# A change to a kernel

A Trainium2 kernel in raw Bass. Each change is traced through the code before it is run; then its result is given, and at the end why.

## The inputs

From the reference program:

~~~python
kernel_name = 'mk_vit_tower_d2_tok_img256_r4_3d72ec'
~~~

The reference program's inputs, by name, type and shape:

~~~text
x: float32 [64, 1, 64, 64]
L0_tok_W: float32 [64, 64]
L0_tok_b: float32 [64]
L0_attn_w_qkv: float32 [64, 192]
L0_attn_b_qkv: float32 [192]
L0_attn_w_proj: float32 [64, 64]
L0_attn_b_proj: float32 [64]
L0_attn_rel_pos_bias: float32 [8, 127]
L0_ffn_W_gat: float32 [64, 16]
L0_ffn_att_src: float32 [4, 4]
L0_ffn_att_dst: float32 [4, 4]
L0_ffn_b_gat: float32 [16]
L0_ffn_ln_gamma: float32 [16]
L0_ffn_ln_beta: float32 [16]
L0_ffn_W1: float32 [4, 64, 128]
L0_ffn_b1: float32 [4, 128]
L0_ffn_W2: float32 [4, 128, 64]
L0_ffn_b2: float32 [4, 64]
L0_ffn_edge_index: int32 [2, 262144]
L1_attn_Wq: float32 [64, 64]
L1_attn_bq: float32 [64]
L1_attn_Wk: float32 [64, 64]
L1_attn_bk: float32 [64]
L1_attn_Wv: float32 [64, 64]
L1_attn_bv: float32 [64]
L1_attn_Wl: float32 [64, 64]
L1_attn_bl: float32 [64]
L1_attn_gamma: float32 [64]
L1_attn_beta: float32 [64]
L1_ffn_gamma: float32 [64]
L1_ffn_beta: float32 [64]
L1_ffn_Wr: float32 [64, 8]
L1_ffn_br: float32 [8]
L1_ffn_W1: float32 [8, 64, 128]
L1_ffn_b1: float32 [8, 128]
L1_ffn_W2: float32 [8, 128, 64]
L1_ffn_b2: float32 [8, 64]
~~~

## The kernel

This version passes the check below. Parts that the changes do not touch are left out, as marked.

~~~python
import itertools
import math
from contextlib import ExitStack
import concourse.bass as bass
from concourse import mybir
F32 = mybir.dt.float32
BF16 = mybir.dt.bfloat16
F16 = mybir.dt.float16
I32 = mybir.dt.int32
ALU = mybir.AluOpType
ACT = mybir.ActivationFunctionType
AX = mybir.AxisListType
P = 128
D = 64
# ... lines 15 to 17 left out
TILES = M // P
# ... lines 19 to 21 left out
E0, E1 = 4, 8
# ... lines 23 to 26 left out
GCH = 8
# ... lines 28 to 37 left out
RCH = 9
RCHUNKS = TILES // 2
# ... lines 40 to 43 left out
def reach(j):
    share = 16384 / P / TILES
    first, last = GCH * j, GCH * j + GCH
# ... lines 47 to 55 left out
NSRC = GH * GE + GH
# ... lines 57 to 65 left out
def bc(ap, n):
    return ap.unsqueeze(len(ap.shape)).broadcast_to([*ap.shape, n])
# ... lines 68 to 76 left out
class Memory:
    def __init__(self, nc, ctx):
        self.nc, self.ctx = nc, ctx
    def sb(self, name, shape, dt=F32):
        return self.ctx.enter_context(self.nc.sbuf_tensor(name, shape, dt))
    def ps(self, name, shape, dt=F32):
        return self.ctx.enter_context(self.nc.psum_tensor(name, shape, dt))
    def sem(self, name):
        return self.ctx.enter_context(self.nc.semaphore(name))
class Stage:
# ... lines 87 to 90 left out
        self.sb, self.ps = m.sb, m.ps
    def sem(self, name):
        self.signals.append(self.nc.alloc_semaphore(name=name))
        return self.signals[-1]
# ... lines 95 to 110 left out
    k.ident = mem.sb("ident", [P, P])
# ... lines 112 to 122 left out
    k.w2 = [mem.sb("moe0_w2", [HID, E0, D]), mem.sb("moe1_w2", [HID, E1, D])]
    k.b2_cols, k.b1_1 = mem.sb("moe1_b2_cols", [P, E1]), mem.sb("moe1_b1_cols", [HID, E1])
    k.pick = mem.sb("pick", [12 * E1, E1 // 2, 4, P], BF16)
    k.pick_small = mem.sb("pick_small", [12 * E1, E1 // 2, 4, 2])
    k.fold = mem.sb("fold", [P, D])
    k.b2_0 = mem.sb("moe0_b2_cols", [P, E0 // 2])
# ... lines 129 to 175 left out
def tokenize(nc, mem, a, k, h, xT_all, edges, lists, loads):
# ... lines 177 to 190 left out
        mem.sem(x) for x in ("constants_filled", "weights_padded", "xT_padded", "constants_selected",
                             "headmask_made", "pick_made", "patch_ones"))
    weight_turned, weight_ready, bias_turned, folds = (
        mem.sem(x) for x in ("wtok_turned", "wtok_ready", "window_bias_turned", "folds_made"))
    cut, turned, copied, mapped, saved = (
# ... lines 196 to 198 left out
        def _(sp):
            sp.dma_start(xrow[0][:], rows[0:P, :]).then_inc(loaded[0], 16)
            sp.dma_start(weight_rows[:], a["L0_tok_W"]).then_inc(weight_loaded, 16)
            sp.dma_start(k.wtok[D:D + 1, :], a["L0_tok_b"].rearrange("(a n) -> a n", a=1)).then_inc(weight_loaded, 16)
            edges.load(sp, a["L0_ffn_edge_index"])
            for c in range(1, n):
                sp.dma_start(xrow[c][:], rows[c * P:(c + 1) * P, :]).then_inc(loaded[c], 16)
            sp.dma_start(bias_rows[:], bass.AP(a["L0_attn_rel_pos_bias"].tensor, 0,
                                               [[1, WIN], [2 * WIN - 1, NH], [1, WIN]])).then_inc(bias_loaded, 16)
            sp.wait_ge(padded, 1)
            with nc.allow_non_contiguous_dma(reason="bias columns"):
                for dst, src in loads:
                    sp.dma_start(dst, src).then_inc(constants_loaded, 16)
            sp.wait_ge(constants_loaded, 16 * len(loads))
# ... lines 213 to 273 left out
        def _(act):
            for c in range(n):
                act.wait_ge(turned, c + 1)
                if c > 1:
                    act.wait_ge(mapped, c - 1)
                act.activation(xT[c % 2][0:D, :].rearrange("k (s j) -> k s j", j=8),
                               pT[c % 2][:].rearrange("k j s -> k s j"), ACT.Copy).then_inc(copied, 1)
            act.wait_ge(bias_turned, 1)
            act.activation(k.relbias[:], bias_ps[:], ACT.Copy)
# ... lines 283 to 313 left out
def normalize(nc, mem, k, h, xn, xT, call, projections, weight=None, out=None, affine=None,
              beside=None, halves=None, offset=None):
    s, xc, sq, xs, pT, pj = k.ln_s, xn, k.big, k.ln_xs, k.ln_pT, k.ln_pj
    step, centered, squared, summed, rooted, inverted, scaled, turned, evacuated, mapped, saved = k.ln_sems
# ... lines 318 to 360 left out
        def _(pool):
            for c in range(n):
                pool.wait_ge(inverted, groups + c // 2 + 1)
                if c > 1:
                    pool.wait_ge(turned, chunks + c - 1)
                part = slice(4 * c, 4 * c + 4)
                pool.tensor_tensor(xs[c % 2][:], xc[:, part, :], bc(s[:, 4, part], D), ALU.mult)\
                    .then_inc(scaled, 1)
        @block.scalar
        def _(act):
            def evacuate(c):
                act.wait_ge(turned, chunks + c + 1)
                x = xT[0:D, c * 512:(c + 1) * 512] if halves is None else halves[:, c * 256:(c + 1) * 256]
                if affine is None:
                    ins = act.activation(x, pT[c % 2][:], ACT.Copy)
                else:
                    ins = act.activation(x, pT[c % 2][:], ACT.Identity, bias=affine[:, 1:2], scale=affine[:, 0:1])
                ins.then_inc(evacuated, 1)
            for g in range(G + 3):
                if g < G:
                    part = slice(8 * g, 8 * g + 8)
                    act.wait_ge(centered, groups + g + 1)
                    act.activation(sq[:, part, :], xc[:, part, :], ACT.Square).then_inc(squared, 1)
                if 0 < g <= G:
                    part = slice(8 * g - 8, 8 * g)
                    act.wait_ge(summed, groups + g)
                    act.activation(s[:, 3, part], s[:, 2, part], ACT.Sqrt, bias=k.eps[:, 0:1], scale=1.0 / D)\
                       .then_inc(rooted, 1)
                if g > 2:
                    evacuate(2 * g - 6)
                    evacuate(2 * g - 5)
# ... lines 392 to 419 left out
def window_attention(nc, mem, k, xT, h, edges, lists):
# ... lines 421 to 440 left out
     proj_done, added, zeroed, ones) = (mem.sem("wa_" + x) for x in names)
    n = TILES
    OW = 2 * (HD + 1)
    with nc.Block() as block:
        @block.sync
        def _(sp):
            edges.store_lo(sp)
        @block.gpsimd
        def _(pool):
            def keys(c, b, first):
                pool.wait_ge(qk_ready, c + 1)
                if not first:
                    pool.wait_ge(scores_done, c - 1)
                pool.tensor_tensor(kbd[b][:], bc_at(qk[b][:, 1, :], 1, NH),
                                   bc(k.headmask[:, 0, :], WIN), ALU.mult).then_inc(kbd_ready, 1)
            for b in range(2):
                keys(b, b, True)
            with pool.Fori(1, n // 2) as i:
                for b in range(2):
                    keys(2 * i + b, b, False)
        @block.tensor
        def _(pe):
# ... lines 463 to 489 left out
            def turn(c, b, first):
                pe.wait_ge(exp_done, c + 1)
                if not first:
                    pe.wait_ge(probsT_ready, c - 1)
                for g in range(NH // 2):
                    ins = pe.transpose(t_ps[b][:, g, :], pr[b][:, 2 * g:2 * g + 2, :], k.ident[:])
                ins.then_inc(probs_turned, 1)
# ... lines 497 to 539 left out
        def _(act):
# ... lines 541 to 562 left out
            def turned(c, b, first):
# ... lines 564 to 593 left out
        def _(dve):
            def bias(c, b, first):
# ... lines 596 to 602 left out
            def scale(c, b, first):
# ... lines 604 to 611 left out
            def add(c, b):
                dve.wait_ge(proj_done, c + 1)
                dve.tensor_tensor(h[:, bass.ds(c, 1), :].rearrange("p a d -> p (a d)"),
                                  h[:, bass.ds(c, 1), :].rearrange("p a d -> p (a d)"),
                                  o_ps[b][:, 256:256 + D], ALU.add).then_inc(added, 1)
# ... lines 617 to 636 left out
class EdgeLists:
# ... lines 638 to 642 left out
        self.keys, self.other = mem.sb("edge_keys", [P, EC]), mem.sb("edge_other", [P, EC])
        self.lasts = self.scratch[:, 2 * EC:3 * EC]
        self.rest = self.scratch[:, 3 * EC:3 * EC + REST]
# ... lines 646 to 650 left out
        self.counts, self.before = mem.sb("found_counts", [P, TILES]), mem.sb("found_before", [P, TILES])
# ... lines 652 to 669 left out
        self.done = 0
        self.now = -1
    def load(self, sp, edges):
        edges = edges.rearrange("a (p c) -> a p c", p=P)
# ... lines 674 to 693 left out
    def constants(self, pool):
# ... lines 695 to 710 left out
        pool.tensor_copy(self.iota_rep[:], bc(self.iota16[:], 2)).then_inc(self.filled, 1)
    def after(self, dve, ins):
        ins.then_inc(self.step, 1)
        self.done += 1
        dve.wait_ge(self.step, self.done)
    def halve(self, dve, source, low, high):
        n = source.shape[1] // 2
        dve.tensor_tensor(low, source[:, 0:n], source[:, n:2 * n], ALU.min).then_inc(self.step, 1)
# ... lines 719 to 723 left out
    def form(self, dve, k):
        A, B, L = self.keys[:], self.other[:], self.lasts
        rest = self.rest
# ... lines 727 to 847 left out
        turned = self.bank[:, 0:2 * P].rearrange("p (x q) -> p x q", x=2)
        dve.wait_ge(self.turned, 1)
        dve.tensor_copy(self.loT[:, 0, :], turned[:, 0]).then_inc(self.turned_out, 1)
        dve.tensor_copy(self.loT[0:SC - P, 1, :], turned[0:SC - P, 1]).then_inc(self.turned_out, 1)
# ... lines 852 to 872 left out
    def split(self, dve, part, digits):
# ... lines 874 to 879 left out
    def multiply(self, pe, c, k):
# ... lines 881 to 900 left out
        if c == TURN_STEP + 2:
            pe.wait_ge(self.decoded, 1)
            pe.transpose(self.bank[:, 0:P], self.slot_lo[:, 0:P], k.ident[:])
            pe.transpose(self.bank[0:SC - P, P:2 * P], self.slot_lo[:, P:SC], k.ident[:]).then_inc(self.turned, 1)
# ... lines 905 to 912 left out
    def find_more(self, dve):
# ... lines 914 to 922 left out
        rest = self.rest
        with dve.Fori(0, trips) as i:
            eight = self.eight[:]
            dve.max(eight, rest).then_inc(self.found_more, 1)
            dve.wait_ge(self.found_more, 3 * i + 1)
            dve.sem_inc(self.passed, 1)
            dve.match_replace(rest, eight, rest, 0.0).then_inc(self.found_more, 1)
            dve.tensor_copy(self.more[:, bass.ts(i, 8)], eight).then_inc(self.found_more, 1)
            dve.wait_ge(self.found_more, 3 * i + 3)
def graph_router(nc, mem, a, k, hg, edges, lists, xT, ys, gates):
# ... lines 933 to 936 left out
    last, counts = mem.sb("last_row", [P, NSRC]), mem.sb("last_counts", [P, TILES])
# ... lines 938 to 946 left out
    step = mem.sem("nodes_step")
    src_ready, dst_ready, max_ready, top_ready, table_ready, nobody_ready = (
        mem.sem(x) for x in ("src_rows_ready", "dst_rows_ready", "src_max_ready", "src_top_ready", "dst_table_ready",
                             "nobody_ready"))
    src_stored, last_loaded, dst_stored = (
        mem.sem(x) for x in ("src_rows_stored", "last_row_loaded", "dst_rows_stored"))
    self_shift, last_shift, self_exp, last_exp = (
        mem.sem(x) for x in ("self_shifted", "last_shifted", "self_exp", "last_exp"))
# ... lines 955 to 957 left out
    loop = Stage(mem)
# ... lines 959 to 963 left out
    hs = [room[:, b * 512:(b + 1) * 512] for b in range(2)]
# ... lines 965 to 968 left out
    parts = [room[:, b * 3 * n:(b + 1) * 3 * n].rearrange("p (c s v) -> p c s v", c=RCH, s=3) for b in range(2)]
# ... lines 970 to 979 left out
    lo_row = [loop.sb(f"edge_onehot_T{b}", [P, RCH * P], BF16) for b in range(2)]
    near_row = [loop.sb(f"edge_near_T{b}", [P, NEAR * P], BF16) for b in range(2)]
# ... lines 982 to 984 left out
    xkey, xnode = loop.sb("more_key", [P, GX], I32), loop.sb("more_node", [P, GX], I32)
    xlo, xhi = loop.sb("more_lo", [P, GX], I32), loop.sb("more_hi", [P, GX], I32)
    xsi, xdi = loop.sb("more_src_index", [P, GX], I32), loop.sb("more_dst_index", [P, GX], I32)
    xgs, xgd = loop.sb("more_src_row", [P, GX, NSRC]), loop.sb("more_dst_row", [P, GX, NDST])
    xe = loop.sb("more_e", [P, 2, GX, GH])
    xval = loop.sb("more_values", [P, GX, GH, GE + 1])
    room = room[:, 2 * P:].bitcast(F32)
    xolo = room[:, 0:GX * P].rearrange("p (c q) -> p c q", c=GX)
    xohi = room[:, GX * P:GX * (P + TILES)].rearrange("p (c q) -> p c q", c=GX)
    iota16 = loop.sb("iota_bf16", [P, P], BF16)
    both = [loop.ps(f"edge_both{b}", [P, 512]) for b in range(2)]
    dst_ps = [t[:, 0:RCH * 3 * NDST].rearrange("p (c s f) -> p c s f", c=RCH, s=3) for t in both]
    sum_ps = [t[:, 256:256 + 2 * 3 * NV].rearrange("p (t s v) -> p t s v", t=2, s=3) for t in both]
    HALF = TILES // 2 * NV
# ... lines 999 to 1012 stand in the diff
    (more_step, more_keyed, more_src, more_dst, more_shifted, more_exp, more_ready, more_used) = (
        mem.sem("more_" + x) for x in ("step", "keyed", "src_gathered", "dst_gathered", "shifted", "exp", "ready",
                                       "used"))
    w1, w2 = k.w1[0], k.w2[0]
    REDUCE, MIDDLE = RCHUNKS // 2, RCHUNKS // 2 + 1
    ends = list(itertools.accumulate((2, 1, 1, 1, 1, 1, 2, 3, 0, 1, 3, 3, 3, 2, 2, 2)))
    assert ends[-1] == COUNT_CHUNKS
    counts_of = [range(a, b) for a, b in zip([0] + ends, ends)]
    with nc.Block() as block:
        @block.vector
        def _(dve):
            done = 0
            def after(ins):
                nonlocal done
                ins.then_inc(step, 1)
                done += 1
                dve.wait_ge(step, done)
            def chunk(c):
# ... lines 1031 to 1036 left out
                dve.tensor_tensor(ee[b][:, 0], src[:, :, W:NSRC], ad[b][:, :, 0:GH], ALU.add).then_inc(added, 1)
                dve.wait_ge(added, c + 1)
# ... lines 1039 to 1041 left out
                dve.tensor_tensor(ee[b][:, 0], ee[b][:, 1], ad[b][:, :, GH:NDST], ALU.subtract).then_inc(shifted, 1)
                dve.wait_ge(exp_done, c + 1)
                dve.tensor_tensor(val[b][:, :, :, 0:GE], src[:, :, 0:W].rearrange("p c (h e) -> p c h e", e=GE),
                                  bc(val[b][:, :, :, GE], GE), ALU.mult).then_inc(weighted, 1)
                dve.wait_ge(weighted, c + 1)
# ... lines 1047 to 1049 left out
                dve.tensor_copy(parts[b][:, :, 0, :], value).then_inc(first_part, 1)
                dve.wait_ge(first_part, c + 1)
                dve.tensor_tensor(left, value, parts[b][:, :, 0, :], ALU.subtract).then_inc(part_left, 1)
                dve.wait_ge(part_left, c + 1)
                dve.tensor_copy(parts[b][:, :, 1, :], left).then_inc(second_part, 1)
# ... lines 1055 to 1064 left out
            def spread(c):
# ... lines 1066 to 1080 left out
            def gather_counts():
                dve.wait_ge(counted, COUNT_CHUNKS)
                dve.wait_ge(parts_ready, RCHUNKS)
                dve.tensor_copy(grouped, count_acc).then_inc(count_grouped, 1)
            def more(i):
# ... lines 1086 to 1106 left out
                dve.tensor_tensor(xspread, bc_at(xval[:].rearrange("p c h e -> p c (h e)"), 2, TILES),
                                  bc(xohi[:], NV), ALU.mult).then_inc(more_ready, 1)
# ... lines 1109 to 1126 left out
            dve.tensor_tensor(table[:, :, 2, :], spare, table[:, :, 1, :], ALU.subtract).then_inc(table_ready, 1)
# ... lines 1128 to 1132 left out
            dve.tensor_copy(iota_twice, bc(iota16[:], 2)).then_inc(iota_ready, 1)
            after(dve.tensor_tensor(e[:, 0], dview, sview, ALU.add))
            after(dve.scalar_tensor_tensor(e[:, 1], e[:, 0], 0.2, e[:, 0], ALU.mult, ALU.max))
            dve.tensor_tensor(e[:, 0], e[:, 1], mview, ALU.subtract).then_inc(self_shift, 1)
# ... lines 1137 to 1140 left out
            dve.tensor_tensor(e[:, 1], e[:, 2], mview, ALU.subtract).then_inc(last_shift, 1)
# ... lines 1142 to 1173 left out
        def _(pool):
            def gather(c):
                b = c % 3
                if c > 2:
                    pool.wait_ge(weighted, c - 2)
# ... lines 1179 to 1205 left out
        def _(sp):
            def load_lo(c):
                if c > 1:
                    sp.wait_ge(dst_done, c - 1)
                sp.dma_start(lo_row[c % 2][:], bass.AP(edges.lo_dram.tensor, c * RCH * P, [[0, P], [1, RCH * P]]))\
                  .then_inc(lo_loaded[c % 2], 16)
            sp.wait_ge(nobody_ready, 2)
            sp.dma_start(srow_dram[M:M + 1, :], nobody[:]).then_inc(src_stored, 16)
            sp.wait_ge(src_ready, 2)
            sp.dma_start(srow_dram[0:M].rearrange("(t p) f -> p t f", p=P), srow[:]).then_inc(src_stored, 16)
            sp.wait_ge(src_stored, 32)
            sp.dma_start(last[:], bass.AP(srow_dram.tensor, (M - 1) * NSRC, [[0, P], [1, NSRC]]))\
              .then_inc(last_loaded, 16)
            sp.wait_ge(edges.lo_stored, 32)
            for c in range(2):
                load_lo(c)
            sp.wait_ge(dst_ready, 1)
            sp.dma_start(drow_dram.rearrange("(t p) f -> p t f", p=P), drow[:]).then_inc(dst_stored, 16)
            for c in range(2, RCHUNKS):
                load_lo(c)
            sp.wait_ge(dst_stored, 16)
        @block.scalar
        def _(act):
            def gelu(u):
                act.wait_ge(h_done, u + 1)
                if u > 1:
                    act.wait_ge(y_done, u // 2)
# ... lines 1233 to 1240 stand in the diff
            act.activation(from_last[:, :, :, GE], e[:, 1], ACT.Exp).then_inc(last_exp, 1)
            for c in range(RCHUNKS):
                act.wait_ge(shifted, c + 1)
                act.activation(val[c % 2][:, :, :, GE], ee[c % 2][:, 0], ACT.Exp).then_inc(exp_done, 1)
                for u in (2 * c, 2 * c + 1):
# ... lines 1246 to 1251 stand in the diff
                    with act.Fori(0, trips) as i:
# ... lines 1253 to 1258 stand in the diff
                b = c % 2
                pe.wait_ge(lo_matched, c + 1)
                if c > 1:
                    pe.wait_ge(taken, c - 1)
                near, far = (table[:, 2 * c + x].rearrange("p s f -> p (s f)") for x in range(2))
                for j in range(RCH):
                    rows, cols = dst_ps[b][:, j].rearrange("p s f -> p (s f)"), slice(j * P, (j + 1) * P)
# ... lines 1266 to 1270 left out
            def sums(c):
# ... lines 1272 to 1275 left out
                for t, first, last in ((0, 0, NEAR), (1, FAR, RCH)):
                    for j in range(first, last):
                        i = j - first
                        ins = pe.matmul(sum_ps[b][:, t].rearrange("p s v -> p (s v)"), onehot[b][t][:, i // 2, :, i % 2],
                                        parts[b][:, j].rearrange("p s v -> p (s v)"), start=j == first,
                                        stop=j == last - 1)
# ... lines 1282 to 1288 left out
                    ins = pe.matmul(count_acc[g:g + D], chi[q][:, j // 2, :, j % 2], clo[q][:, j // 2, :, j % 2], start=False, stop=False,
                                    skip_group_check=True)
                ins.then_inc(counted, 1)
            def hidden(u):
                if u > 1:
                    pe.wait_ge(gelu_done, u - 1)
                i, x = divmod(u, E0)
# ... lines 1296 to 1306 stand in the diff
            pe.wait_ge(table_ready, 1)
            fetch(0)
            for c in range(RCHUNKS):
                for u in (2 * c, 2 * c + 1):
# ... lines 1311 to 1316 stand in the diff
                for u in counts_of[c]:
                    count(u)
                if c == MIDDLE:
                    pe.wait_ge(edges.found_more, 3)
                    trips = pe.value_load(edges.limits[0:1, 1:2], min_val=1, max_val=XC // GX)
                    with pe.Fori(0, trips) as i:
                        pe.wait_ge(more_ready, i + 1)
                        for j in range(GX):
                            rows = xspread[:, j].rearrange("p t v -> p (t v)")
                            for half in range(2):
                                ins = pe.matmul(acc[:, half, 0:HALF], xolo[:, j, :],
                                                rows[:, half * HALF:(half + 1) * HALF], start=False, stop=False,
# ... lines 1329 to 1334 stand in the diff
                          skip_group_check=True)
            for part in (acc[:, 0, 0:HALF], acc[:, 1, 0:HALF], count_acc, count_sum):
                ins = pe.matmul(part, k.zero_mm[:, 0:P], k.zero_mm[:, 0:part.shape[1]], start=False, stop=True,
                                skip_group_check=True)
            ins.then_inc(finished, 1)
    loop.__exit__()
# ... lines 1341 to 1343 left out
    scores = mem.sb("router_scores", [P, TILES, E0])
    rden = mem.sb("router_rden", [P, TILES, GH])
    centered, squared, var_ready, std_ready = (
        mem.sem(f"agg_{x}") for x in ("centered", "squared", "var_ready", "std_ready"))
    fstep = mem.sem("agg_step")
    with nc.Block() as block:
        @block.vector
        def _(dve):
            done = 0
            def after(ins):
                nonlocal done
                ins.then_inc(fstep, 1)
                done += 1
                dve.wait_ge(fstep, done)
            after(dve.tensor_copy(counts[:], count_sum))
            flat = from_last[:].rearrange("p t h e -> p t (h e)")
            after(dve.tensor_tensor(flat, flat, bc(counts[:], NV), ALU.mult))
# ... lines 1361 to 1373 left out
            dve.tensor_tensor(nrm, agg, bc(st[:, 1], W), ALU.subtract).then_inc(centered, 1)
# ... lines 1375 to 1384 left out
        def _(act):
            act.wait_ge(centered, 1)
            act.activation(sq, nrm, ACT.Square).then_inc(squared, 1)
            act.wait_ge(var_ready, 1)
            act.activation(st[:, 3], st[:, 2], ACT.Sqrt, bias=k.eps[:, 0:1], scale=1.0 / W).then_inc(std_ready, 1)
# ... lines 1390 to 1392 left out
        def _(dve):
            top.shift(dve)
            for _ in top.choose(dve, slice(0, TILES)):
                pass
        @block.scalar
        def _(act):
            top.exponentials(act)
class TopTwo:
    def __init__(self, mem, lower, E, scores, gates, name):
# ... lines 1402 to 1404 left out
        self.step, self.shifted, self.exp_done = (
            mem.sem(f"{name}_choose_{x}") for x in ("step", "shifted", "exp_done"))
        self.lower, self.E, self.scores, self.gates = lower, E, scores, gates
        self.done = 0
    def after(self, dve, ins):
        ins.then_inc(self.step, 1)
        self.done += 1
        dve.wait_ge(self.step, self.done)
    def shift(self, dve):
        self.after(dve, dve.tensor_reduce(self.s[:, 0], self.scores[:], AX.X, ALU.max))
        dve.tensor_tensor(self.z[:], self.scores[:], bc(self.s[:, 0], self.E), ALU.subtract).then_inc(self.shifted, 1)
# ... lines 1416 to 1418 left out
    def choose(self, dve, tiles):
        E, scores, sel = self.E, self.scores[:, tiles], self.sel[:, tiles]
        same, ahead = self.same[:, tiles], self.ahead[:, tiles]
        others, own = bc_at(scores, 2, E), bc(scores, E)
# ... lines 1423 to 1426 left out
        self.after(dve, dve.tensor_tensor(flat, flat, bc_at(low, 1, tiles.stop - tiles.start), ALU.mult))
# ... lines 1428 to 1430 left out
        yield
        self.after(dve, dve.tensor_reduce(sel, ahead, AX.X, ALU.add))
        dve.wait_ge(self.exp_done, 1)
        self.after(dve, dve.scalar_tensor_tensor(sel, sel, 2.0, self.z[:, tiles], ALU.is_lt, ALU.mult))
        self.after(dve, dve.tensor_reduce(self.s[:, 1, tiles], sel, AX.X, ALU.add))
        self.after(dve, dve.reciprocal(self.s[:, 2, tiles], self.s[:, 1, tiles]))
# ... lines 1437 to 1528 stand in the diff
    R, G_SETS, UNITS = 3 * E, TILES // 4, TILES // 8 * E1
    rest = mem.sb("gate_rest", [P, TILES, E])
    part = [mem.sb(f"gate_part{j}", [P, TILES, E], BF16) for j in range(3)]
    parts = mem.sb("gate_parts", [P, TILES, 3, E])
    gT = [mem.sb(f"moe1_gT{b}", [4 * R, 2, P], BF16) for b in range(2)]
    pick_small = mem.sb("moe1_pick_small", [4 * R, E, 2, 2])
    pick = mem.sb("moe1_pick", [4 * R, E, 2, P], BF16)
    hs = [mem.sb(f"moe1_hidden{b}", [P, 2, 512]) for b in range(2)]
    tmp = [mem.sb(f"moe1_weighted{b}", [P, 512]) for b in range(2)]
    acc = [mem.sb(f"moe1_acc{b}", [P, 512]) for b in range(2)]
    G = [mem.sb(f"moe1_G{b}", [P, 512]) for b in range(2)]
    h_ps = [mem.ps(f"moe1_h_ps{b}", [P, 2, 512]) for b in range(2)]
    y_ps = [mem.ps(f"moe1_y_ps{b}", [P, 512]) for b in range(2)]
    G_ps, small_ps = mem.ps("moe1_G_ps", [P, 512]), mem.ps("moe1_small_ps", [P, 512])
    g_ps, f_ps = small_ps[0:4 * R, 0:2 * P].rearrange("r (s q) -> r s q", s=2), small_ps[:, 2 * P:4 * P]
    (cleared, picked, pick_ready, split, g_turned, gT_ready, spread, G_ready, h_done, gelu_done, y_done, weighted,
     added, folded, summed) = (mem.sem("moe1_" + x) for x in (
         "cleared", "picked", "pick_ready", "split", "g_turned", "gT_ready", "spread", "G_ready", "h_done",
         "gelu_done", "y_done", "weighted", "added", "folded", "summed"))
    stored = mem.sem("output_stored")
    with nc.Block() as block:
        @block.tensor
        def _(pe):
            def hidden(u):
                i, e = divmod(u, E)
                if u > 1:
                    pe.wait_ge(gelu_done, u - 1)
                for a in range(2):
                    half = slice(a * D, (a + 1) * D)
                    ins = pe.matmul(h_ps[u % 2][:, a], w1[half, e, :], x2[half, i * 512:(i + 1) * 512])
                ins.then_inc(h_done, 1)
            def output(u):
                pe.wait_ge(gelu_done, u + 1)
                if u > 1:
                    pe.wait_ge(weighted, u - 1)
                for a in range(2):
                    ins = pe.matmul(y_ps[u % 2][a * D:(a + 1) * D, :], w2[:, u % E, :], hs[u % 2][:, a])
                ins.then_inc(y_done, 1)
            def turn(i):
                pe.wait_ge(split, 8 * i + 8)
                if i > 0:
                    pe.wait_ge(gT_ready, i)
                    pe.wait_ge(summed, 2 * i - 2)
                for s in range(2):
                    x = 8 * i + 4 * s
                    ins = pe.transpose(g_ps[:, s], parts[:, x:x + 4].rearrange("p t j e -> p (t j e)"), k.ident[:])
                ins.then_inc(g_turned, 1)
            def gates_of(u):
                i, e = divmod(u, E)
                pe.wait_ge(gT_ready, i + 1)
                if u == 0:
                    pe.wait_ge(pick_ready, 1)
                if u > 0:
                    pe.wait_ge(G_ready, u)
                for q in range(4):
                    ins = pe.matmul(G_ps[:, q * P:(q + 1) * P], pick[:, e, q % 2, :], gT[i % 2][:, q // 2])
                ins.then_inc(spread, 1)
            def fold(v):
                i, s = divmod(v, 2)
                pe.wait_ge(added, E * (i + 1))
                pe.wait_ge(gT_ready, min(i + 2, UNITS // E))
                if v > 0:
                    pe.wait_ge(summed, v)
                for q in range(2):
                    x = (2 * s + q) * P
                    ins = pe.matmul(f_ps[:, q * P:(q + 1) * P], acc[i % 2][:, x:x + P], k.ident[:])
                ins.then_inc(folded, 1)
# ... lines 1596 to 1612 left out
        def _(act):
            def gelu(u):
                act.wait_ge(h_done, u + 1)
                if u > 1:
                    act.wait_ge(y_done, u - 1)
                act.activation(hs[u % 2][:], h_ps[u % 2][:], ACT.Gelu, bias=k.b1_1[:, u % E:u % E + 1])\
                   .then_inc(gelu_done, 1)
            def turned(i):
                act.wait_ge(g_turned, i + 1)
                if i > 1:
                    act.wait_ge(spread, E * (i - 1))
                act.activation(gT[i % 2][:], g_ps, ACT.Copy).then_inc(gT_ready, 1)
            def gate(u):
                act.wait_ge(spread, u + 1)
                if u > 1:
                    act.wait_ge(weighted, u - 1)
                act.activation(G[u % 2][:], G_ps[:], ACT.Copy).then_inc(G_ready, 1)
            top.exponentials(act)
            act.wait_ge(picked, 3)
            act.activation(pick[:].rearrange("r e t (a m) -> r (e t a) m", a=2),
                           bc(pick_small[:].rearrange("r e t a -> r (e t a)"), D), ACT.Copy).then_inc(pick_ready, 1)
# ... lines 1634 to 1645 left out
        def _(dve):
            def weigh(u):
                e = u % E
                dve.wait_ge(y_done, u + 1)
                dve.wait_ge(G_ready, u + 1)
                if u > 1:
                    dve.wait_ge(added, u - 1)
                dve.scalar_tensor_tensor(tmp[u % 2][:], y_ps[u % 2][:], k.b2_cols[:, e:e + 1], G[u % 2][:], ALU.add,
                                         ALU.mult).then_inc(weighted, 1)
            def total(v):
                dve.wait_ge(folded, v + 1)
                tiles = h[:, 4 * v:4 * v + 4, :].rearrange("p t d -> p (t d)")
                dve.tensor_tensor(tiles, tiles, f_ps, ALU.add).then_inc(summed, 1)
            def form_gates(i):
                tiles = slice(8 * i, 8 * i + 8)
                yield from top.choose(dve, tiles)
                source = gates[:, tiles]
                for j in range(3):
                    dve.tensor_copy(part[j][:, tiles], source).then_inc(split, 1)
                    dve.wait_ge(split, 8 * i + 3 * j + 1)
                    dve.tensor_copy(parts[:, tiles, j, :], part[j][:, tiles]).then_inc(split, 1)
                    if j < 2:
                        dve.tensor_tensor(rest[:, tiles], source, part[j][:, tiles], ALU.subtract).then_inc(split, 1)
                        source = rest[:, tiles]
                    dve.wait_ge(split, 8 * i + min(3 * j + 3, 8))
# ... lines 1671 to 1687 left out
        def _(pool):
            pool.memset(pick_small[:], 0.0).then_inc(cleared, 1)
            pool.wait_ge(cleared, 1)
            for j in range(3):
                pool.affine_select(pick_small[:], pick_small[:], [[-1, E], [-2 * R, 2], [-R, 2]], ALU.not_equal, 1.0,
                                   base=-j * E, channel_multiplier=1).then_inc(picked, 1)
                pool.wait_ge(picked, j + 1)
            for u in range(UNITS):
                i, e = divmod(u, E)
                pool.wait_ge(weighted, u + 1)
                if e == 0:
                    if i > 1:
                        pool.wait_ge(folded, 2 * i - 2)
                    pool.tensor_copy(acc[i % 2][:], tmp[u % 2][:]).then_inc(added, 1)
                else:
                    pool.wait_ge(added, u)
                    pool.tensor_tensor(acc[i % 2][:], acc[i % 2][:], tmp[u % 2][:], ALU.add).then_inc(added, 1)
        @block.sync
        def _(sp):
            tokens = out.rearrange("(t r) s d -> (r s) t d", r=2)
            for i in range(4):
                sp.wait_ge(summed, 2 * i + 2)
                tiles = slice(i * TILES // 4, (i + 1) * TILES // 4)
                sp.dma_start(tokens[:, tiles, :], h[:, tiles, :]).then_inc(stored, 16)
            sp.wait_ge(stored, 64)
def image_attention(nc, mem, k, xT, yT, stats):
# ... lines 1714 to 1729 left out
    (x_ready, qk_done, v_done, qk_ready, v_ready, scores_done, max_done, shifted, exp_done, sum_done, rsum_done,
     probs_done, turned, probsT_ready, o_done, oT_ready, y_done, y_saved, counted, ones, xs_zeroed, oT_zeroed) = (
         mem.sem("ia_" + x) for x in names)
# ... lines 1733 to 1743 left out
    with nc.Block() as block:
        @block.gpsimd
        def _(pool):
            def take(c, b, first):
                if not first:
                    pool.wait_ge(v_done, c - 1)
                pool.tensor_copy(xs[b][0:D + 1].rearrange("d a r s -> d (a r s)"), xT[:, bass.ts(c, 512)])\
                    .then_inc(x_ready, 1)
            def normal(c, b, first):
                pool.wait_ge(rsum_done, c + 1)
                if not first:
                    pool.wait_ge(turned, c - 1)
                pool.tensor_tensor(pr[b][:], ex[b][:], bc(rs[b][:], WIN), ALU.mult).then_inc(probs_done, 1)
            def step(c, b, first):
                if has(c, 2):
                    take(c + 2, b, False)
                if has(c, 1):
                    normal(c + 1, 1 - b, isinstance(c, int) and c == 0)
            for b in range(2):
                pool.memset(xs[b][D:P], 0.0).then_inc(xs_zeroed, 1)
            pool.wait_ge(xs_zeroed, 2)
            take(0, 0, True)
            take(1, 1, True)
            normal(0, 0, True)
            steps(pool, step)
        @block.tensor
        def _(pe):
# ... lines 1771 to 1780 left out
            def values_in(c, b, first):
                if not first:
                    pe.wait_ge(y_saved, c - 1)
# ... lines 1784 to 1802 left out
            def turn(c, b, first):
                pe.wait_ge(probs_done, c + 1)
                if not first:
                    pe.wait_ge(probsT_ready, c - 1)
                pe.sem_inc(k.pe_passed, 1)
                for p in range(4):
                    ins = pe.transpose(t_ps[b][:, p, :], pr[b][:, p, :], k.ident[:])
                ins.then_inc(turned, 1)
# ... lines 1811 to 1818 left out
            def project(c, b):
                pe.wait_ge(oT_ready, c + 1)
                pe.sem_inc(k.pe_passed, 1)
                pe.matmul(v_ps[b][:], k.wl1[:, 3, :], oT[b][:]).then_inc(y_done, 1)
# ... lines 1823 to 1842 left out
        def _(act):
# ... lines 1844 to 1849 left out
            def values_in(c, b, first):
# ... lines 1851 to 1853 left out
                act.activation(v[b][:].rearrange("s w d -> s (w d)"), v_ps[b][:], ACT.Copy).then_inc(v_ready, 1)
            def exps(c, b, first):
# ... lines 1856 to 1858 left out
                act.activation(ex[b][:], sc[b][:], ACT.Exp, scale=1.0 / D).then_inc(exp_done, 1)
            def turn(c, b, first):
                act.wait_ge(turned, c + 1)
                if not first:
                    act.wait_ge(o_done, c - 1)
                act.activation(prT[b][:], t_ps[b][:], ACT.Copy).then_inc(probsT_ready, 1)
            def output(c, b, first):
                act.wait_ge(o_done, c + 1)
                if not first:
                    act.wait_ge(y_done, c - 1)
                act.activation(oT[b][0:D, :], qk_ps[b][0:D, :], ACT.Copy).then_inc(oT_ready, 1)
# ... lines 1870 to 1884 left out
        def _(dve):
# ... lines 1886 to 1890 left out
            def shift(c, b, first):
# ... lines 1892 to 1896 left out
                dve.tensor_tensor(sc[b][:], s_ps[b][:], bc(mx[b][:], WIN), ALU.subtract).then_inc(shifted, 1)
# ... lines 1898 to 1904 left out
            def save(c, b):
                dve.wait_ge(y_done, c + 1)
                dve.tensor_copy(yT[:, bass.ts(c, 512)], v_ps[b][:]).then_inc(y_saved, 1)
            def step(c, b, first):
# ... lines 1909 to 1912 left out
                dve.wait_ge(y_saved, c + 1)
# ... lines 1914 to 1917 left out
def batch_norm_add(nc, mem, k, xT, yT, stats, h):
# ... lines 1919 to 1923 left out
    step, var_ready, std_ready, scaled, relued, summed, turned, added = (
        mem.sem("bn_" + x) for x in ("step", "var_ready", "std_ready", "scaled", "relued", "summed", "turned", "added"))
    n = 8
    with nc.Block() as block:
        @block.vector
        def _(dve):
# ... lines 1930 to 1935 left out
            def scale(c, b, first):
                if not first:
                    dve.wait_ge(relued, c - 1)
                dve.tensor_scalar(z[b][:], yT[:, bass.ts(c, 512)], mv[:, 0:1], mv[:, 3:4], ALU.subtract,
                                  ALU.mult).then_inc(scaled, 1)
            def total(c, b, first):
                dve.wait_ge(relued, c + 1)
                if not first:
                    dve.wait_ge(turned, c - 1)
                dve.tensor_tensor(s[b][:], r[b][:], xT[0:D, bass.ts(c, 512)], ALU.add).then_inc(summed, 1)
            def add(c, b):
                dve.wait_ge(turned, c + 1)
                dve.tensor_tensor(h[:, bass.ts(c, 4), :], h[:, bass.ts(c, 4), :], t_ps[b][:], ALU.add)\
                   .then_inc(added, 1)
# ... lines 1950 to 1966 left out
        def _(act):
            act.wait_ge(var_ready, 1)
            act.activation(mv[:, 2:3], mv[:, 1:2], ACT.Sqrt, bias=k.eps[0:D, 0:1]).then_inc(std_ready, 1)
            def relu(c, b, first):
                act.wait_ge(scaled, c + 1)
                if not first:
                    act.wait_ge(summed, c - 1)
                act.activation(r[b][:], z[b][:], ACT.Relu, bias=k.bn[:, 1:2]).then_inc(relued, 1)
            twice(act, n, relu)
        @block.tensor
        def _(pe):
            def turn(c, b, first):
                pe.wait_ge(summed, c + 1)
                if not first:
                    pe.wait_ge(added, c - 1)
                pe.sem_inc(k.pe_passed, 1)
                for t in range(4):
                    ins = pe.transpose(t_ps[b][:, t, :], s[b][:, t * P:(t + 1) * P], k.ident[0:D, 0:D])
                ins.then_inc(turned, 1)
            twice(pe, n, turn)
class Names:
    pass
def program(nc, a, out):
    Stage.cooling = []
    with ExitStack() as ctx:
        mem = Memory(nc, ctx)
        k = Names()
        h = mem.sb("h", [P, TILES, D])
        xn = mem.sb("xn", [P, TILES, D])
        xT_padded = mem.sb("xT", [P, M])
        xT = xT_padded[0:D + 1, :]
        k.big = mem.sb("squares", [P, TILES, D])
# ... lines 1999 to 2001 left out
        gates = [mem.sb("gates0", [P, TILES, E0]), mem.sb("gates1", [P, TILES, E1])]
        logits = mem.sb("logits1", [P, TILES, E1])
        k.pe_passed, k.pool_passed = mem.sem("tensor_waits_passed"), mem.sem("gpsimd_waits_passed")
        def stage():
            return Stage(mem)
        k.ln_sems = [mem.sem(f"ln_{x}") for x in (
            "step", "centered", "squared", "summed", "rooted", "inverted", "scaled", "turned", "evacuated",
            "mapped", "saved")]
        calls = [0, 0]
        def norm(name, **kw):
            with stage() as m:
                if "halves" in kw:
                    k.ln_pT = [m.ps(f"{name}_pT{b}", [P, 256]) for b in range(2)]
                    k.ln_pj = [m.ps(f"{name}_pj{b}", [P, 2, 512]) for b in range(2)]
                else:
                    k.ln_pT = [m.ps(f"{name}_pT{b}", [D, 512]) for b in range(2)]
                    k.ln_pj = [m.ps(f"{name}_pj{b}", [P, 4, GH * GE]) for b in range(2)]
                normalize(nc, m, k, h, xn, xT, *calls, **kw)
            calls[0] += 1
            calls[1] += "weight" in kw
# ... lines 2022 to 2028 stand in the diff
            def pull(dve, c):
                edges.now = TILES
                next(lists, None)
            norm("ln0")
            with stage() as m:
                window_attention(nc, m, k, xT, h, edges, lists)
            norm("ln1", weight=k.wgat[:], out=hg, beside=pull)
            with stage() as m:
                graph_router(nc, m, a, k, hg, edges, lists, xT, ys, gates[0])
            with stage() as m:
                combine(nc, m, k, ys, gates[0], h)
# ... lines 2040 to 2047 left out
        with stage() as m:
            x2 = m.sb("xT_halves", [P, M // 2])
            norm("ln3", weight=k.wr[:], out=logits, affine=k.affine, halves=x2, offset=k.br)
            experts(nc, m, k, x2, logits, gates[1], h, out)
# ... lines 2052 to 2070 left out
~~~

## The check

Each version is built for the chip and then run in the instruction-level simulator with its race detector on. The run must end, and the outputs must be finite and agree with the reference within bounds. A version can fail by a data race, a semaphore race, a deadlock, NaN or inf, wrong values, a read of memory that it has not written, or a refusal by the build. The simulator fills memory that was never written with NaN and refuses most reads of bytes that still belong to an earlier tile.

## Change 1, to the kernel above

~~~diff
--- before.py
+++ after.py
@@ -999,14 +999,16 @@
     count_acc, count_sum = acc[:, 0, HALF:HALF + D], acc[:, 1, HALF:HALF + TILES]
     grouped = left.rearrange("p c v -> p (c v)")[:, 0:D]
     h_ps = [loop.ps(f"moe0_h_ps{b}", [P, 512]) for b in range(2)]
-    y_ps = [loop.ps(f"moe0_y_ps{b}", [P, 512]) for b in range(2)]
+    y_ps, yT_ps = loop.ps("moe0_y_ps", [P, 512]), loop.ps("moe0_yT_ps", [P, 4, P])
+    y = [loop.sb(f"moe0_y{b}", [P, 512]) for b in range(2)]
     (dst_done, dst_taken, added, leaky, shifted, exp_done, weighted, first_part, part_left, second_part, parts_ready,
      summed, taken, finished) = (mem.sem("edge_" + x) for x in (
          "dst_done", "dst_taken", "added", "leaky", "shifted", "exp_done", "weighted", "first_part", "part_left",
          "second_part", "parts_ready", "summed", "taken", "finished"))
     clo_ready, chi_ready, counted, iota_ready, count_grouped = (
         mem.sem("count_" + x) for x in ("lo_ready", "hi_ready", "used", "iota_ready", "grouped"))
-    h_done, gelu_done, y_done, y_saved = (mem.sem("moe0_" + x) for x in ("h_done", "gelu_done", "y_done", "y_saved"))
+    h_done, gelu_done, y_done, y_saved, y_turned, rows_saved = (mem.sem("moe0_" + x) for x in (
+        "h_done", "gelu_done", "y_done", "y_saved", "y_turned", "rows_saved"))
     gathered = [mem.sem(f"edge_gathered{b}") for b in range(3)]
     lo_loaded, lo_matched = [mem.sem(f"edge_lo_loaded{b}") for b in range(2)], mem.sem("edge_lo_matched")
     near_matched, near_ready, far_ready = (mem.sem("edge_" + x) for x in ("near_matched", "near_ready", "far_ready"))
@@ -1233,8 +1235,15 @@
                 act.activation(hs[u % 2], h_ps[u % 2][:], ACT.Gelu).then_inc(gelu_done, 1)
             def save(c):
                 act.wait_ge(y_done, c + 1)
-                act.activation(ys[c % 2][c // 8][:, c // 2 % 4 * 512:(c // 2 % 4 + 1) * 512], y_ps[c % 2][:],
-                               ACT.Identity, bias=k.b2_0[:, c % 2:c % 2 + 1]).then_inc(y_saved, 1)
+                if c > 1:
+                    act.wait_ge(y_turned, c - 1)
+                act.activation(y[c % 2][:], y_ps[:], ACT.Identity, bias=k.b2_0[:, c % 2:c % 2 + 1])\
+                   .then_inc(y_saved, 1)
+            def save_rows(c):
+                tiles, two = slice(c // 2 % 2 * 4, c // 2 % 2 * 4 + 4), slice(c % 2 * 2, c % 2 * 2 + 2)
+                act.wait_ge(y_turned, c + 1)
+                act.activation(ys[c // 4][:, tiles, two, :].rearrange("p t e d -> p t (e d)"), yT_ps[:], ACT.Copy)\
+                   .then_inc(rows_saved, 1)
             act.wait_ge(self_shift, 1)
             act.activation(own[:, :, :, GE], e[:, 0], ACT.Exp).then_inc(self_exp, 1)
             act.wait_ge(last_shift, 1)
@@ -1246,6 +1255,8 @@
                     gelu(u)
                 if c > 0:
                     save(c - 1)
+                if c > 1:
+                    save_rows(c - 2)
                 if c == MIDDLE:
                     act.wait_ge(edges.found_more, 3)
                     trips = act.value_load(edges.limits[0:1, 1:2], min_val=1, max_val=XC // GX)
@@ -1253,6 +1264,8 @@
                         act.wait_ge(more_shifted, i + 1)
                         act.activation(xval[:, :, :, GE], xe[:, 0], ACT.Exp).then_inc(more_exp, 1)
             save(RCHUNKS - 1)
+            save_rows(RCHUNKS - 2)
+            save_rows(RCHUNKS - 1)
         @block.tensor
         def _(pe):
             def fetch(c):
@@ -1296,11 +1309,18 @@
                 pe.matmul(h_ps[u % 2][:], w1[:, x, :], xT[:, i * 512:(i + 1) * 512]).then_inc(h_done, 1)
             def output(c):
                 pe.wait_ge(gelu_done, 2 * c + 2)
-                if c > 1:
-                    pe.wait_ge(y_saved, c - 1)
+                if c > 0:
+                    pe.wait_ge(y_saved, c)
                 for r in range(2):
-                    ins = pe.matmul(y_ps[c % 2][r * D:(r + 1) * D, :], w2[:, 2 * (c % 2) + r, :], hs[r])
+                    ins = pe.matmul(y_ps[r * D:(r + 1) * D, :], w2[:, 2 * (c % 2) + r, :], hs[r])
                 ins.then_inc(y_done, 1)
+            def turn(c):
+                pe.wait_ge(y_saved, c + 1)
+                if c > 0:
+                    pe.wait_ge(rows_saved, c)
+                for t in range(4):
+                    ins = pe.transpose(yT_ps[:, t, :], y[c % 2][:, t * P:(t + 1) * P], k.ident[:])
+                ins.then_inc(y_turned, 1)
             for part in (acc[:, 0, 0:HALF], acc[:, 1, 0:HALF], count_acc, count_sum):
                 pe.matmul(part, k.zero_mm[:, 0:P], k.zero_mm[:, 0:part.shape[1]], start=True, stop=False,
                           skip_group_check=True)
@@ -1311,6 +1331,8 @@
                     hidden(u)
                 if c > 0:
                     output(c - 1)
+                if c > 1:
+                    turn(c - 2)
                 if c + 1 < RCHUNKS:
                     fetch(c + 1)
                 sums(c)
@@ -1329,6 +1351,8 @@
                                                 skip_group_check=True)
                         ins.then_inc(more_used, 1)
             output(RCHUNKS - 1)
+            turn(RCHUNKS - 2)
+            turn(RCHUNKS - 1)
             pe.wait_ge(count_grouped, 1)
             for x in range(2):
                 pe.matmul(count_sum[x * D:(x + 1) * D], grouped, k.fold[:, x::2], start=False, stop=False,
@@ -1437,92 +1461,40 @@
         self.after(dve, dve.tensor_tensor(self.gates[:, tiles], sel, bc(self.s[:, 2, tiles], E), ALU.mult))
         yield
 def combine(nc, mem, k, ys, gates, h):
-    R, n = 3 * E1, TILES // 4
-    parts = mem.sb("gate0_parts", [P, TILES, 3, E1])
-    piece = mem.sb("gate0_part", [P, TILES, E0], BF16)
-    rest = mem.sb("gate0_rest", [P, TILES, E0])
-    gT = [mem.sb(f"gate0_T{b}", [4 * R, P], BF16) for b in range(2)]
-    tmp = [[mem.sb(f"gated{p}{b}", [P, 512]) for b in range(2)] for p in range(2)]
-    g_ps = [mem.ps(f"gate0_T_ps{b}", [4 * R, P]) for b in range(2)]
-    G_ps = [[mem.ps(f"gate0_G_ps{p}{b}", [P, 512]) for b in range(2)] for p in range(2)]
-    f_ps = [mem.ps(f"gate0_fold_ps{b}", [P, 4, D]) for b in range(2)]
-    split, zeroed, turned, copied, spread, gated, folded, added = (
-        mem.sem("combine_" + x) for x in ("split", "zeroed", "turned", "copied", "spread", "gated", "folded", "added"))
+    n, last = len(ys), len(ys) - 1
+    weighted, halved, quartered, last_quartered, added, scaled = (
+        mem.sem("combine_" + x) for x in ("weighted", "halved", "quartered", "last_quartered", "added", "scaled"))
+    def tiles(q):
+        return slice(8 * q, 8 * q + 8)
     with nc.Block() as block:
+        @block.vector
+        def _(dve):
+            for q in range(n):
+                y = ys[q]
+                if q < last:
+                    dve.tensor_tensor(y, y, bc(gates[:, tiles(q), :], D), ALU.mult).then_inc(weighted, 1)
+                    dve.wait_ge(weighted, q + 1)
+                else:
+                    dve.wait_ge(scaled, 8 * E0)
+                dve.tensor_tensor(y[:, :, 0:2, :], y[:, :, 0:2, :], y[:, :, 2:4, :], ALU.add).then_inc(halved, 1)
+            dve.wait_ge(halved, n)
+            dve.tensor_tensor(y[:, :, 0, :], y[:, :, 0, :], y[:, :, 1, :], ALU.add).then_inc(last_quartered, 1)
+            dve.wait_ge(last_quartered, 1)
+            dve.tensor_tensor(h[:, tiles(last), :], h[:, tiles(last), :], y[:, :, 0, :], ALU.add)
         @block.gpsimd
         def _(pool):
-            pool.memset(parts[:, :, :, E0:E1], 0.0).then_inc(zeroed, 1)
-        @block.vector
-        def _(dve):
-            done = 0
-            source = gates[:]
-            for j in range(3):
-                dve.tensor_copy(piece[:], source).then_inc(split, 1)
-                done += 1
-                dve.wait_ge(split, done)
-                dve.tensor_copy(parts[:, :, j, 0:E0], piece[:]).then_inc(split, 1)
-                done += 1
-                if j < 2:
-                    dve.tensor_tensor(rest[:], source, piece[:], ALU.subtract).then_inc(split, 1)
-                    done += 1
-                    source = rest[:]
-                dve.wait_ge(split, done)
-            def add(c):
-                dve.wait_ge(folded, c + 1)
-                tiles = h[:, 4 * c:4 * c + 4, :]
-                dve.tensor_tensor(tiles, tiles, f_ps[c % 2][:], ALU.add).then_inc(added, 1)
-            for c in range(n):
-                for p in range(2):
-                    dve.wait_ge(spread, 2 * c + p + 1)
-                    if c > 1:
-                        dve.wait_ge(folded, c - 1)
-                    y = ys[p][c // 4][:, c % 4 * 512:(c % 4 + 1) * 512]
-                    dve.tensor_tensor(tmp[p][c % 2][:], y, G_ps[p][c % 2][:], ALU.mult).then_inc(gated, 1)
-                if c > 0:
-                    add(c - 1)
-            add(n - 1)
+            for q in range(last):
+                y = ys[q]
+                pool.wait_ge(halved, q + 1)
+                pool.tensor_tensor(y[:, :, 0, :], y[:, :, 0, :], y[:, :, 1, :], ALU.add).then_inc(quartered, 1)
+                pool.wait_ge(quartered, q + 1)
+                pool.tensor_tensor(h[:, tiles(q), :], h[:, tiles(q), :], y[:, :, 0, :], ALU.add).then_inc(added, 1)
         @block.scalar
         def _(act):
-            for c in range(n):
-                act.wait_ge(turned, c + 1)
-                if c > 1:
-                    act.wait_ge(spread, 2 * c - 2)
-                act.activation(gT[c % 2][:], g_ps[c % 2][:], ACT.Copy).then_inc(copied, 1)
-        @block.tensor
-        def _(pe):
-            def turn(c):
-                if c > 1:
-                    pe.wait_ge(copied, c - 1)
-                pe.transpose(g_ps[c % 2][:], parts[:, 4 * c:4 * c + 4].rearrange("p t j e -> p (t j e)"), k.ident[:])\
-                  .then_inc(turned, 1)
-            def gates_of(c):
-                pe.wait_ge(copied, c + 1)
-                for p in range(2):
-                    if c > 1:
-                        pe.wait_ge(gated, 2 * c - 3 + p)
-                    for t in range(4):
-                        ins = pe.matmul(G_ps[p][c % 2][:, t * P:(t + 1) * P], k.pick[:, p, t, :], gT[c % 2][:])
-                    ins.then_inc(spread, 1)
-            def fold(c):
-                pe.wait_ge(gated, 2 * c + 2)
-                if c > 1:
-                    pe.wait_ge(added, c - 1)
-                for t in range(4):
-                    for p in range(2):
-                        ins = pe.matmul(f_ps[c % 2][:, t, :], tmp[p][c % 2][:, t * P:(t + 1) * P], k.fold[:],
-                                        start=p == 0, stop=p == 1)
-                ins.then_inc(folded, 1)
-            pe.wait_ge(zeroed, 1)
-            pe.wait_ge(split, 8)
-            turn(0)
-            turn(1)
-            gates_of(0)
-            for c in range(n):
-                if c + 2 < n:
-                    turn(c + 2)
-                if c + 1 < n:
-                    gates_of(c + 1)
-                fold(c)
+            for t in range(8):
+                for e in range(E0):
+                    act.activation(ys[last][:, t, e, :], ys[last][:, t, e, :], ACT.Copy,
+                                   scale=gates[:, 8 * last + t, e:e + 1]).then_inc(scaled, 1)
 def experts(nc, mem, k, x2, logits, gates, h, out):
     top = TopTwo(mem, k.lower, E1, logits, gates, "moe1")
     w1, w2, E = k.w1[1], k.w2[1], E1
@@ -2022,7 +1994,8 @@
         loads = allocate_constants(mem, a, k)
         with stage() as em:
             edges = EdgeLists(em, nc)
-            ys = [[t[:].rearrange("p t d -> p (t d)") for t in (xn, k.big)], [edges.keys[:], edges.other[:]]]
+            ys = [t.rearrange("p (t e d) -> p t e d", e=E0, d=D) for t in
+                  [t[:].rearrange("p t d -> p (t d)") for t in (xn, k.big)] + [edges.keys[:], edges.other[:]]]
             with stage() as m:
                 lists = edges.form(nc.vector, k)
                 tokenize(nc, m, a, k, h, xT_padded, edges, lists, loads)
~~~

### Trace

Step 1. Hunks in order.
- 999: `y_ps` goes from two banks to one. `yT_ps` [P,4,P] is new, and so is SBUF `y` (2 x [P,512] fp32). New semaphores are `y_turned` and `rows_saved`.
- 1233: ACT `save` writes `y[c%2]`, and new `save_rows` copies `yT_ps` into `ys[c//4]`.
- 1246, 1253: `save_rows(c-2)` joins each ACT trip, with two calls in the tail.
- 1296: PE `output` uses the single `y_ps`. New `turn` makes four transposes into `yT_ps`.
- 1311, 1329: `turn(c-2)` joins each PE trip, with `turn(14)` and `turn(15)` in the tail.
- 1437: `combine` is rewritten without PE, on DVE, Pool and ACT, with six semaphores.
- 2022: `ys` becomes four views (t e d) over xn, k.big, keys and other.

Step 2. Constants. The output loop has four slices ending at `summed` 2, 4, 6, 8, with four tiles per fold, so TILES = 32. Then RCHUNKS = 16, which agrees with the 16 entries of `ends`. xn and k.big have 32*64 = 2048 columns. The width EC of keys and other is left out. The removed code sliced them to column 2048, so EC is at least 2048. The new full-view multiply with eight tiles of gates needs exactly 2048. No printed line contradicts that.

Step 3. Index mapping. `hidden(u)` uses `divmod(u, E0)`. For c=5, u=10,11 gives i=2 and x=2,3. `output(5)` puts expert 2 on partitions 0:64 and expert 3 on 64:128, with `w2[:, 2*(c%2)+r]`. After the transpose, yT_ps[token, t, r*64+d] holds tiles 8..11. `save_rows(5)` takes ys[1], tiles 0:4, experts 2:4. ys[1] is tiles 8..15 in `combine`, which matches. For c=15: i=7, tiles 28..31; ys[3], tiles 4:8, experts 2:4. For c=0: ys[0], tiles 0:4, experts 0:2. The bias column c%2 is applied before the transpose, per (r,d) partition, as before.

Step 4. Banks. `both` takes two, `acc` two, `h_ps` two, and formerly `y_ps` two. Now one bank is y_ps (2048 B) and one is yT_ps (4*128*4 = 2048 B). The count is unchanged. Each tensor fills a bank, so PE writing yT_ps while ACT reads y_ps is no collision.

Step 5. Is the single `y_ps` overwritten too early? `output(c)` waits `y_saved` >= c, meaning save(c-1) has completed. ACT `save(c)` waits `y_done` >= c+1. Both directions are closed, for example c=1: wait y_saved 1, set by save(0).

Step 6. `y[c%2]`: save(c) for c>1 waits `y_turned` >= c-1, so turn(c-2) has read that slot. turn(c) waits `y_saved` c+1. `yT_ps`: turn(c) waits `rows_saved` >= c, that is save_rows(c-1), and save_rows(c) waits `y_turned` c+1. Each semaphore has one incrementing engine. The increment on the fourth transpose covers the earlier three, since the Trainium skill's TensorE page says MATMULs complete in program order.

Step 7. Do the added waits make a cycle? PE trip c runs hidden(2c), hidden(2c+1), output(c-1), turn(c-2), fetch(c+1), sums(c). ACT trip c runs exp, the two gelus, save(c-1), save_rows(c-2).
- c=2: output(1) needs y_saved 1 (save(0), ACT trip 1). That needs y_done 1 from PE trip 1. turn(0) needs y_saved 1. ACT save(1) needs y_done 2 from PE trip 2. save_rows(0) needs y_turned 1.
- c=9: output(8) needs y_saved 8 (save(7), ACT trip 8). turn(7) needs rows_saved 7 (save_rows(6), trip 8), which needs y_turned 7 from PE trip 8. ACT trip 9 clears save_rows(7) before its Fori; its partner turn(7) lies before PE's own Fori.
- The new reach is PE trip c onto ACT trip c-1. ACT trip c-1 begins with `shifted` >= c. The visible input to that is chunk c-1's dst rows, fetched in PE trip c-2, since fetch runs one ahead. The first lines of `chunk` are left out, but the fetch is one trip early.
- gelu(2c) needs y_done c from output(c-1), which PE reaches after hidden(2c+1), waiting only gelu_done 2c. That is met by trip c-1's gelus.

Step 8. Tail. PE: output(15) needs gelu_done 32 and y_saved 15, set by save(14) in ACT trip 15. turn(14) needs y_saved 15 and rows_saved 14 (save_rows(13), trip 15, after turn(13) in PE trip 15). ACT: save(15) needs y_done 16 and y_turned 14; save_rows(14) needs y_turned 15. turn(15) then needs y_saved 16 and rows_saved 15; save_rows(15) needs y_turned 16. Every wait is met by an earlier partner. All 16 calls occur once.

Step 9. Are ys buffers written while still in use? xn still starts at chunk 0, though its upper half is now filled by chunk 3. keys is now written at chunks 8..11 (formerly from chunk 1) and other at 12..15 (formerly from 9), both later. k.big moves forward: save_rows(4) runs in ACT trip 6, where formerly save(8) ran in trip 9. No printed router line reads k.big. The aliases `room`, `left` and `xspread` are set in left-out lines. `hs` lives in room through chunk 15, so room could not overlap k.big before either. The `more` loop at chunk 9 overlapped the old writes to it too. A residue stays unprinted.

Step 10. `combine`, DVE. q=0..2: multiply, `wait_ge(weighted, q+1)`, add experts 2,3 onto 0,1, inc halved. q=3: wait scaled 32. ACT issues 8*E0 = 32 increments on disjoint [P,64] rows, so nothing is partial. After the loop y is ys[3]; halved 4, then last_quartered 1, then h tiles 24..31. Same-engine read-after-write is waited each time.

Step 11. Pool: q waits halved q+1, adds slots 0 and 1, waits quartered q+1, and adds into h tiles 8q..8q+7. DVE never returns to ys[q]. h slices 0..23 and 24..31 are disjoint. The last DVE add has no increment; the next reader is beyond the block's end, like the un-incremented `k.relbias` copy.

Step 12. Legality. Pool operands are all SBUF. The gates broadcast [P,8,4,64] has three free dims, the same rank as `val`'s multiply. Activation with a [P,1] scale pointer is described by the skill's ScalarE page; the fp32 gates column qualifies. Whether the builder objects to Copy with such a scale is not shown; the page says bias and scale work the same whatever the function. The (e d) merge has strides 64 and 1 and is contiguous. fp32 transposes land in fp32 PSUM.

Step 13. Removed waits in `combine`: split, zeroed, turned, copied, spread, gated, folded and added guarded buffers that no longer exist.

Step 14. Space. The loop stage grows by 2*2048 B = 4096 B per partition. The total cannot be formed from printed lines. Router semaphores grow by two and combine's fall by two.

Step 15. Weighing. No certain fault is found. The riskiest new access is `save_rows` into k.big three trips earlier, then single-bank `y_ps` reuse, closed by `pe.wait_ge(y_saved, c)`. The open points are SBUF room for 4 KiB and unseen aliases. The forecast is that the version should pass.

Verdict before the run: it passes the check (chance of passing: 83 in 100).

### Result

The version passed the check. It also gave the right result on a Trainium2 chip.

## Why change 1 passed

A near version failed with a semaphore race:

~~~text
SemaphoreRace: DVE (I-6409) increments semaphore 237:combine_quartered from 3 to 4 and is not ordered after Pool (I-6417)'s wait for it >= 1, which can be met by Pool (I-6415) (incremented it to 1) and also by this update: on hardware the wait may pass after either.
~~~

From that version to this one:

~~~diff
--- before.py
+++ after.py
@@ -1463,6 +1463,6 @@
 def combine(nc, mem, k, ys, gates, h):
     n, last = len(ys), len(ys) - 1
-    weighted, halved, quartered, added, scaled = (
-        mem.sem("combine_" + x) for x in ("weighted", "halved", "quartered", "added", "scaled"))
+    weighted, halved, quartered, last_quartered, added, scaled = (
+        mem.sem("combine_" + x) for x in ("weighted", "halved", "quartered", "last_quartered", "added", "scaled"))
     def tiles(q):
         return slice(8 * q, 8 * q + 8)
@@ -1479,6 +1479,6 @@
                 dve.tensor_tensor(y[:, :, 0:2, :], y[:, :, 0:2, :], y[:, :, 2:4, :], ALU.add).then_inc(halved, 1)
             dve.wait_ge(halved, n)
-            dve.tensor_tensor(y[:, :, 0, :], y[:, :, 0, :], y[:, :, 1, :], ALU.add).then_inc(quartered, 1)
-            dve.wait_ge(quartered, n)
+            dve.tensor_tensor(y[:, :, 0, :], y[:, :, 0, :], y[:, :, 1, :], ALU.add).then_inc(last_quartered, 1)
+            dve.wait_ge(last_quartered, 1)
             dve.tensor_tensor(h[:, tiles(last), :], h[:, tiles(last), :], y[:, :, 0, :], ALU.add)
         @block.gpsimd
~~~

`combine` could most easily have broken at the quartering add, which Pool does for `ys[0]` to `ys[2]` and DVE for `ys[3]`. In this version `quartered` is incremented by Pool alone, so `pool.wait_ge(quartered, q + 1)` can only mean that Pool's own add `q` is complete. DVE's add increments `last_quartered`, and `dve.wait_ge(last_quartered, 1)` guards the read into `h`.

The near version had DVE increment `quartered` too. Before that increment DVE waits only on `weighted`, `scaled` and `halved`, which DVE and ACT raise. Nothing makes DVE wait for Pool. The message states the result: DVE (I-6409) raises the semaphore from 3 to 4 and is not ordered after Pool (I-6417)'s wait for >= 1, which Pool (I-6415) or DVE could satisfy. If DVE came first, Pool could pass that wait while its slot-0 sum was unfinished and add stale data into `h`; that schedule on a chip is not run. The deciding rule: an increment that a wait did not count, but that could stand in for one that it counted, must be ordered after that wait or after the increments that the wait counted, and DVE's was ordered after neither.

The data do not overlap: Pool updates `h` tiles 0 to 23, DVE tiles 24 to 31. In the loop stage, `pe.wait_ge(y_saved, c)` protects the single `y_ps`, and `pe.wait_ge(rows_saved, c)` protects `yT_ps`. The check passed, and a Trainium2 chip gave the right result.

The trace in hindsight. The forecast was right. Steps 5 to 8 closed the loop-stage handshakes with correct counts. Steps 10 and 11 closed the data order in `combine`, but never asked who increments `quartered` and `last_quartered`, which is the near version's fault; step 6 made that test only for the loop stage.

Step 7 is false in "The new reach is PE trip c onto ACT trip c-1": `hidden(2c+1)` already waited for `gelu_done` 2c, raised by the gelus of ACT trip c-1.

Step 9 rested on unprinted aliases, step 4 on the unprinted declaration of `acc`, and step 14 on an unformed space total. The build and check settle that the space fits and that the `Copy` with a pointer scale is accepted; the chip result supports the values.

To carry over. When a chain of adds is divided between two engines, list for each semaphore every engine that increments it, and check that no increment from one engine can meet a wait meant for the other's work.
